# A change to a kernel

A Trainium2 kernel in Tile. Each change is traced through the code before it is run; then its result is given, and at the end why.

## The inputs

From the reference program:

~~~python
kernel_name = 'mk_adj_resnorm_d4_adj_128_860c49'
~~~

The reference program's inputs, by name, type and shape:

~~~text
x: float32 [2708, 128]
adj: float32 [2708, 2708]
L1_gnn_msg_w: float32 [128, 256]
L1_gnn_msg_b: float32 [128]
L1_gnn_upd_w: float32 [128, 256]
L1_gnn_upd_b: float32 [128]
L1_gnn_ln_w: float32 [128]
L1_gnn_ln_b: float32 [128]
L2_gnn_W: float32 [128, 128]
L2_gnn_b: float32 [128]
L2_gnn_gamma: float32 [128]
L2_gnn_beta: float32 [128]
L3_gnn_w1: float32 [4, 128, 128]
L3_gnn_w2: float32 [4, 128, 128]
L3_gnn_a: float32 [4, 128]
L3_gnn_Wlin: float32 [4, 128, 128]
L3_gnn_w: float32 [512, 128]
~~~

## The kernel

This version passes the check below. Parts that the changes do not touch are left out, as marked.

~~~python
from contextlib import ExitStack
import concourse.bass as bass
import concourse.tile as tile
from concourse import mybir
from concourse.bass import ds
from concourse.masks import make_identity
from concourse._compat import with_exitstack
FP = mybir.dt.float32
AF = mybir.ActivationFunctionType
ALU = mybir.AluOpType
AX = mybir.AxisListType
PSUM = bass.MemoryType.PSUM
P = 128
N = 2708
D = 128
NFULL = N // P
NREM = N - NFULL * P
NBLK = NFULL + 1
# ... lines 19 to 33 left out
GROUPS = [(0, SPLIT), (SPLIT, NBLK)]
# ... lines 35 to 49 left out
TAKEN = [0, 1, 2, NFULL, *range(3, 19), 20, 19]
# ... lines 51 to 80 left out
):
    nc = tc.nc
    const = ctx.enter_context(tc.tile_pool(name="const", bufs=1))
    ident = const.tile([P, P], FP, name="ident")
    make_identity(nc, ident)
    x_nat = const.tile([P, NBLK, D + 1], FP, name="x_nat")
    nc.gpsimd.memset(x_nat[:, NFULL, :], 0.0)
    nc.gpsimd.memset(x_nat[:, :, D : D + 1], 1.0)
    for b0, b1 in ((0, 3), (3, NFULL)):
        nc.scalar.dma_start(
            x_nat[:, b0:b1, 0:D], x[b0 * P : b1 * P, :].rearrange("(b p) d -> p b d", p=P)
        )
    nc.scalar.dma_start(x_nat[0:NREM, NFULL, 0:D], x[NFULL * P : N, :])
    xs = x_nat[:, :, 0:D]
    def column(pool, src, name):
        t = pool.tile([P, 1], FP, name=name)
        nc.scalar.dma_start(t, src.unsqueeze(1))
# ... lines 98 to 102 left out
    def over_blocks(row):
        return row.unsqueeze(1).to_broadcast((P, NBLK, D))
    def layernorm(pool, h, dst):
        red = pool.tile([P, NBLK], FP, name="ln_red")
        rstd = pool.tile([P, NBLK], FP, name="ln_rstd")
        sq = pool.tile([P, NBLK, D], FP, name="ln_sq")
        nc.vector.tensor_reduce(red, h, AX.X, ALU.add)
        nc.vector.tensor_scalar(red, red, 1.0 / D, None, ALU.mult)
        nc.vector.tensor_tensor(
            h, h, red.unsqueeze(2).to_broadcast((P, NBLK, D)), ALU.subtract
        )
        nc.scalar.activation(sq, h, AF.Square)
        nc.vector.tensor_reduce(rstd, sq, AX.X, ALU.add)
# ... lines 116 to 118 left out
        nc.vector.tensor_tensor(
            dst, h, rstd.unsqueeze(2).to_broadcast((P, NBLK, D)), ALU.mult
        )
    turn = [0]
    def evacuate(dst, src):
# ... lines 124 to 126 left out
        else:
            nc.scalar.copy(dst, src)
    def transposed_x(pool, psum):
        xt = pool.tile([P, N], FP, name="xt")
        for c0, cw in CHUNKS:
            pt = psum.tile([P, 512], FP, name="pt_x", tag="pt")
            for o in range(0, cw, P):
                n = min(P, cw - o)
                nc.tensor.transpose(
                    pt[:, o : o + n], x_nat[0:n, (c0 + o) // P, 0:D], ident[0:n, 0:n]
                )
            evacuate(xt[:, c0 : c0 + cw], pt[:, 0:cw])
        return xt
    def transposed_weight(pool, psum, src, name):
        raw = pool.tile([P, P], FP, name="raw_w", tag="raw_w", bufs=2)
        nc.scalar.dma_start(raw, src)
        pt = psum.tile([P, 512], FP, name="pt_w", tag="pt")
        nc.tensor.transpose(pt[:, 0:P], raw, ident)
        t = pool.tile([P, P], FP, name=name)
        nc.vector.tensor_copy(t, pt[:, 0:P])
        return t
    def transpose_rows(psum, dst, rows, n):
        for c0, cw in CHUNKS:
            pt = psum.tile([P, 512], FP, name="pt_r", tag="pt")
            pv = pt.rearrange("p (b i) -> p b i", i=P)
            full = cw // P
            for o in range(0, cw, P):
                k = min(P, cw - o)
                nc.tensor.transpose(
                    pv[0:k, o // P, 0:n], rows[0:n, c0 + o : c0 + o + k], ident[0:n, 0:n]
                )
            b0 = c0 // P
            if full:
                evacuate(dst[:, b0 : b0 + full, 0:n], pv[:, 0:full, 0:n])
            if cw % P:
                evacuate(dst[0 : cw % P, b0 + full, 0:n], pv[0 : cw % P, full, 0:n])
    keep = ctx.enter_context(tc.tile_pool(name="keep", bufs=1))
    tables = ctx.enter_context(tc.tile_pool(name="tables", bufs=1, space=bass.MemoryType.DRAM))
# ... lines 165 to 171 stand in the diff
    RW = HD + D + HEADS
    t2_dram = tables.tile([NBLK * P, RW], FP, name="t2_dram")
    ls = keep.tile([P, NBLK, LW], FP, name="ls")
    idx = keep.tile([P, NBLK, SLOTS], I32, name="idx")
    perm = keep.tile([P, NBLK], I32, name="perm")
    flag = keep.tile([P, 1], I32, name="flag")
    wrong = keep.tile([P, NBLK, 5], FP, name="wrong")
    nc.gpsimd.memset(wrong, 0.0)
    lists3 = keep.tile([P, 6, LW], FP, name="lists3")
    nc.gpsimd.memset(lists3, 0.0)
    idx3 = keep.tile([P, CHUNK3[NB3]], I32, name="idx3")
    val3 = keep.tile([P, CHUNK3[NB3]], FP, name="val3")
    rank = keep.tile([P, NBLK], I32, name="rank")
    node3 = keep.tile([P, NB3, 2], FP, name="node3")
    nc.gpsimd.memset(node3, 0.0)
    to3 = keep.tile([P, NB3], I32, name="to3")
    in32 = keep.tile([P, 1], FP, name="in32")
    wrong3 = keep.tile([P, NB3], FP, name="wrong3")
    nc.gpsimd.memset(wrong3, 0.0)
    ones = keep.tile([P, P], FP, name="ones")
    nc.gpsimd.memset(ones, 1.0)
    def natural(dram, b0, b1):
        return dram[b0 * P : b1 * P, :].rearrange("(b p) w -> p b w", p=P)
    def gather(dst, table, index):
# ... lines 196 to 237 left out
    def deviation(small, n, count, h, sums, newton=True):
        var = small.tile([P, 4], FP, name="ln_var")
        junk = small.tile([P, D], BF, name="ln_junk")
        nc.vector.tensor_scalar(sums, sums, -1.0 / D, None, ALU.mult)
        for j in range(count):
            nc.scalar.activation(
                junk[0:n], h[:, j, :], AF.Square, bias=sums[:, j : j + 1],
# ... lines 245 to 255 left out
    def normalised(small, n, count, h, sums, dst, newton=True):
        var = deviation(small, n, count, h, sums, newton)
        for j in range(count):
            nc.vector.tensor_scalar(
                dst[:, j, :], h[:, j, :], sums[:, j : j + 1], var[0:n, j : j + 1],
                ALU.add, ALU.mult,
            )
    def quads():
        parts = [(b, 4) for b in range(0, 20, 4)] + [(20, 1), (21, 1)]
        return [(b, c, BLOCKS[b + c - 1][1]) for b, c in parts]
    graph = ExitStack()
    own_ps = graph.enter_context(tc.tile_pool(name="own_ps", bufs=1, space=PSUM))
    def banks(name):
        return [bank.tile([P, 512], FP, name=f"{name}{i}", tag="bank") for i in range(6)]
    with ExitStack() as layer:
        ring = layer.enter_context(tc.tile_pool(name="ring", bufs=RING))
        work = layer.enter_context(tc.tile_pool(name="work", bufs=1))
        small = layer.enter_context(tc.tile_pool(name="small", bufs=2))
# ... lines 274 to 276 left out
        sums_ps = part.enter_context(tc.tile_pool(name="sums_ps", bufs=7, space=PSUM))
# ... lines 278 to 284 left out
        for t in (k1, k2):
            nc.gpsimd.memset(t[:, NFULL, :], 0.0)
# ... lines 287 to 301 left out
        def weight(src, name):
            raw = small.tile([P, P], FP, name="raw_w")
            nc.sync.dma_start(raw, src)
            pt = own_ps.tile([P, 512], FP, name="pt_w", tag="own")
            nc.tensor.transpose(pt[:, 0:P], raw, ident)
            t = work.tile([P, P], FP, name=name)
            nc.scalar.copy(t, pt[:, 0:P])
            return t
        accs0 = [sums_ps.tile([P, 512], FP, name=f"acc0_{i}", tag="bank") for i in range(7)]
        def acc_parts(jb):
            if jb == NFULL:
# ... lines 313 to 325 left out
        def count_and_sum(b, rows):
            r0, n = BLOCKS[b]
            for jb in sorted(range(NBLK), key=lambda jb: (jb != b, b == 0 or jb != NFULL, jb)):
# ... lines 329 to 396 left out
        def ranking(g):
            b0, b1 = GROUPS[g]
            nb, rows = b1 - b0, min(N, b1 * P) - b0 * P
            key = small.tile([P, nb], FP, name=f"key{g}", bufs=1)
            nkey = small.tile([P, nb], FP, name=f"nkey{g}", bufs=1)
            nc.vector.tensor_scalar(
                nkey, node[:, b0:b1], -1.0, float(b0 * P + rows - 1), ALU.mult, ALU.add
            )
            nc.vector.scalar_tensor_tensor(
                key, cnt[:, b0:b1], 2048.0, nkey, ALU.mult, ALU.add
            )
            nc.vector.tensor_scalar(nkey, key, -1.0, None, ALU.mult)
            pk = own_ps.tile([P, 512], FP, name="pk", tag="own")
            nc.tensor.transpose(pk[0:nb, 0:P], key, ident)
            key_t = small.tile([nb, P], FP, name=f"key_t{g}", bufs=1)
            nc.scalar.copy(key_t, pk[0:nb, 0:P])
            nc.scalar.dma_start(key_dram[b0:b1, :], key_t)
            key_row = work.tile([P, SPLIT, P], FP, name="key_row")
            nc.scalar.dma_start(key_row[:, 0:nb, :], key_dram[b0:b1, :].partition_broadcast(P))
# ... lines 416 to 423 left out
        def ranked(g):
            b0, b1 = GROUPS[g]
            rows = min(N, b1 * P) - b0 * P
            nc.vector.tensor_scalar(
                rank[:, b0:b1], above[g], 0.5, 0.5 * (rows - 1) + b0 * P, ALU.mult, ALU.add
            )
        def lists(b0, b1):
            nb = b1 - b0
# ... lines 432 to 436 left out
            v1 = k1[:, b0:b1, 0 : SLOTS - 1]
            for at, of in ((0, diag), (SLOTS, node), (2 * SLOTS, cnt), (2 * SLOTS + 1, node)):
                nc.scalar.copy(rows[:, :, at], of[:, b0:b1])
            nc.vector.tensor_copy(code, k2[:, b0:b1, 0 : SLOTS - 1])
# ... lines 441 to 455 left out
        def place(b0, b1, rows):
            for b in range(b0, b1):
# ... lines 458 to 460 left out
                for before in placing if b < SPLIT else []:
                    tc.declare_no_dep(
                        did, before, query=mybir.DependencyQuery.ANY_SYNC,
                        reason="each row has a place of its own",
                    )
                placing.append(did)
        def sorted_lists(g):
            b0, b1 = GROUPS[g]
            full = min(b1, NFULL)
            parts = [(b0, full, P)] + ([(NFULL, NBLK, NREM)] if b1 > full else [])
# ... lines 471 to 498 left out
        def spread(b, po, c0):
# ... lines 500 to 502 left out
            for i, k0 in enumerate((0, SLOTS)):
                part = mine.tile([P, g, c], FP, name=f"spread{g}", tag="spread", bufs=2)
                nc.vector.tensor_tensor(
                    part,
                    lists3[:, b % 6, k0 : k0 + c].unsqueeze(1).to_broadcast((P, g, c)),
                    of_row[g].unsqueeze(2).to_broadcast((P, g, c)),
# ... lines 509 to 538 left out
        for g in KINDS:
# ... lines 540 to 544 left out
            of_row[g] = keep.tile([P, g], FP, name=f"of_row{g}")
# ... lines 546 to 548 left out
            of_chunk[g] = keep.tile([P, j, 4], FP, name=f"of_chunk{g}")
            nc.vector.tensor_tensor(
                of_chunk[g], w.unsqueeze(2).to_broadcast((P, j, 4)),
                four.unsqueeze(1).to_broadcast((P, j, 4)), ALU.mult,
# ... lines 553 to 561 left out
        for i in range(RING):
            take(taken.pop(0))
            if i == 1:
                line = adj[0:1, 0:1]
                for b0, count, n in ((0, NFULL, P), (NFULL, 1, NREM)):
# ... lines 567 to 580 left out
        lnb = row_on_all(work, ln_b, "lnb")
        w2_l2 = work.tile([P, D], FP, name="w2_l2")
        nc.scalar.dma_start(w2_l2, l2_w)
        for b in range(SPLIT):
            run(extract(b, rows_of[b]))
            if b == SPLIT - 1:
                run(place(7, SPLIT, lists(7, SPLIT)))
            for _ in range(2 if b == 2 else 1):
                if taken:
                    take(taken.pop(0))
            if b == 7:
                ranking(0)
            if b == SPLIT - 2:
                nc.vector.tensor_scalar(wrong[:, :, 4], diag, 0.0, None, ALU.is_lt)
                ranked(0)
                run(place(0, 7, lists(0, 7)))
        deg = work.tile([P, 24], FP, name="deg")
        zero = work.tile([P, 24], FP, name="deg_zero")
        nc.vector.memset(deg, 1.0)
        for k in range(7):
            nc.vector.tensor_copy(
                deg[:, 3 * k : 3 * k + 3],
                accs0[k][:, 0 : 3 * (D + 1)].rearrange("p (j e) -> p j e", e=D + 1)[:, :, D],
            )
# ... lines 605 to 610 stand in the diff
        nc.vector.tensor_scalar(zero, zero, -1.0, 1.0, ALU.mult, ALU.add)
        nc.vector.tensor_tensor(deg, deg, zero, ALU.mult)
        brief = part.enter_context(tc.tile_pool(name="brief", bufs=3))
        def layer0(b0, count, n):
            h = brief.tile([P, 4, D], FP, name="h0", bufs=5)
            sums = brief.tile([P, 4], FP, name="sums0", bufs=5)
            var = brief.tile([P, 4], FP, name="var0", bufs=5)
            for j in range(count):
                jb = b0 + j
                k, c0, f0, f1 = acc_parts(jb)[0]
                f1 = min(f1, D)
                two = f1 < D
                nc.vector.scalar_tensor_tensor(
                    h[0:n, j, 0:f1], accs0[k][0:n, c0 : c0 + f1], deg[0:n, jb : jb + 1],
                    xs[0:n, jb, 0:f1], ALU.mult, ALU.add,
                    **({} if two else {"accum_out": sums[0:n, j : j + 1]}),
                )
                if two:
                    nc.vector.scalar_tensor_tensor(
                        h[0:n, j, f1:D], tails[0:n, 0:3], deg[0:n, jb : jb + 1],
                        xs[0:n, jb, f1:D], ALU.mult, ALU.add,
                    )
                    nc.vector.tensor_reduce(sums[0:n, j : j + 1], h[0:n, j, :], AX.X, ALU.add)
            sums, v = sums[0:n, 0:count], var[0:n, 0:count]
            nc.vector.tensor_scalar(sums, sums, -1.0 / D, None, ALU.mult)
            for j in range(count):
                junk = small.tile([P, D], BF, name="ln_junk")
                nc.scalar.activation(
                    junk[0:n], h[0:n, j, :], AF.Square, bias=sums[:, j : j + 1],
                    accum_out=v[:, j : j + 1],
                )
            yield
            nc.vector.tensor_scalar(v, v, 1.0 / D, EPS, ALU.mult, ALU.add)
# ... lines 644 to 653 stand in the diff
            yield
# ... lines 655 to 661 stand in the diff
            pm = sums_ps.tile([P, 4, D], FP, name="pm_d", tag="bank")
            for j in range(count):
                nc.tensor.matmul(
# ... lines 665 to 681 stand in the diff
                        did, before, query=mybir.DependencyQuery.ANY_SYNC,
                        reason="each row has a place of its own",
                    )
                known.append(did)
        known = [0]
        running = []
        ranking(1)
        for quad in [(NFULL, 1, NREM), *quads()[:-1]]:
            running.append(layer0(*quad))
            for steps in reversed(list(running)):
                if next(steps, "done") == "done":
                    running.remove(steps)
        ranked(1)
        known[0] = 1
        while running:
            for steps in reversed(list(running)):
                if next(steps, "done") == "done":
                    running.remove(steps)
        sorted_lists(0)
        part.close()
        hand.close()
        msgs = layer.enter_context(tc.tile_pool(name="msgs", bufs=5))
        mine = layer.enter_context(tc.tile_pool(name="mine", bufs=2))
        bank = graph.enter_context(tc.tile_pool(name="bank", bufs=6, space=PSUM))
        tail_ps = graph.enter_context(tc.tile_pool(name="tail_ps", bufs=1, space=PSUM))
        xw = xs
        def own_row(b):
            n = BLOCKS[b][1]
# ... lines 710 to 716 stand in the diff
            n, kk = BLOCKS[b][1], CAPS[b]
            po = own_ps.tile([P, 512], FP, name="own", tag="own")
            x_st, s_ps = mine.tile([P, P], FP, name="x_st"), po[:, P : 2 * P]
            acc = (po[:, 0:P], po[:, 3 * P : 4 * P])
            nc.tensor.transpose(po[:, 0:n], x_s[0:n, 1, :], ident[0:n, 0:n])
            nc.scalar.copy(x_st[:, 0:n], po[:, 0:n])
            nc.tensor.matmul(s_ps[0:n], lhsT=x_st[:, 0:n], rhs=ws_t, start=True, stop=False)
            nc.tensor.matmul(
                s_ps[0:n], lhsT=ones[0:1, 0:n], rhs=msgb[0:1, :], start=False, stop=True
            )
            parts = mine.tile([P, 2, D], FP, name="parts")
            def weigh(k, m):
                last = acc[k % 2][0:n]
                to = parts[0:n, k % 2, :] if k >= kk - 1 else last
                v = ls[0:n, b, k : k + 1]
                if k < 2:
                    nc.vector.tensor_scalar(to, m, v, None, ALU.mult)
                else:
                    nc.vector.scalar_tensor_tensor(to, m, v, last, ALU.mult, ALU.add)
            mk = x_s[0:n, 0, :]
            nc.vector.tensor_tensor(mk, mk, s_ps[0:n], ALU.add)
            nc.scalar.activation(mk, mk, AF.Gelu)
            weigh(0, mk)
            for c0, c1 in chunks_of(kk):
# ... lines 741 to 745 left out
                nc.vector.tensor_tensor(
                    mk, mk, s_ps[0:n].unsqueeze(1).to_broadcast((n, kc, D)), ALU.add
# ... lines 748 to 754 left out
        def update(b, x_s, x_st, parts):
            n = BLOCKS[b][1]
            tp = tail_ps.tile([P, 512], FP, name="tail")
            for i in range(2):
                nc.tensor.matmul(
                    tp[:, 0:n], lhsT=parts[0:n, i, :], rhs=ident[0:n, 0:n],
# ... lines 761 to 765 left out
            nc.scalar.copy(agg_t[:, 0:n], tp[:, 0:n])
            pn = tp[0:n, P : 2 * P]
            nc.tensor.matmul(pn, lhsT=x_st[:, 0:n], rhs=u1_t, start=True, stop=False)
            nc.tensor.matmul(pn, lhsT=ones[0:1, 0:n], rhs=updb[0:1, :], start=False, stop=False)
# ... lines 770 to 772 left out
            sums = mine.tile([P, 2], FP, name="sums1")
            h, s0, s1 = new[0:n, 0, :], sums[0:n, 0:1], sums[0:n, 1:2]
# ... lines 775 to 785 left out
            nc.tensor.transpose(tp[:, 256 : 256 + n], x_n[0:n, 0, :], ident[0:n, 0:n])
            x_nt = mine.tile([P, P], FP, name="x_nt")
            nc.scalar.copy(x_nt[:, 0:n], tp[:, 256 : 256 + n])
            px = tp[0:n, 384:512]
            nc.tensor.matmul(px, lhsT=x_nt[:, 0:n], rhs=w2_l2, start=True, stop=True)
            nc.scalar.copy(xw[0:n, b, :], px)
        def transposed(b, rows, cleared=False):
            r0, n = BLOCKS[b]
            junk = work.tile([P, N], I8, name="junk")
            nc.scalar.activation(
                junk[0:n, :], rows[0:n, :], AF.Relu, scale=-1.0,
                accum_out=wrong[0:n, b, 0:1],
            )
            if cleared:
                back = small.tile([P, P], FP, name="back")
                nc.scalar.activation(back, ident, AF.Copy, scale=diag[:, b : b + 1])
            for j0 in range(0, NBLK, 4):
                count = min(4, NBLK - j0)
                pt = bank.tile([P, 4, P], FP, name="pt_a", tag="bank")
                at = small.tile([P, 4, P], FP, name="at_sb", bufs=3)
                full = min(count, NFULL - j0)
                for j in range(count):
                    c0, m = BLOCKS[j0 + j]
                    if cleared and j0 + j == b:
                        for i, part in enumerate((rows[0:n, c0 : c0 + m], back[0:n, 0:m])):
                            nc.tensor.matmul(
                                pt[0:m, j, 0:n], lhsT=part, rhs=ident[0:n, 0:n],
                                start=(i == 0), stop=(i == 1),
                            )
                    else:
                        nc.tensor.transpose(
                            pt[0:m, j, 0:n], rows[0:n, c0 : c0 + m], ident[0:n, 0:n]
                        )
                for a, e, m in ((0, full, P), (full, count, NREM)):
                    if e > a:
                        nc.scalar.copy(at[0:m, a:e, 0:n], pt[0:m, a:e, 0:n])
                        q0 = (j0 + a) * P
                        nc.sync.dma_start(
                            at_dram[q0 : q0 + (e - a - 1) * P + m, r0 : r0 + n].rearrange(
                                "(b p) i -> p b i", p=m
                            ),
                            at[0:m, a:e, 0:n],
                        )
        accs2 = []
# ... lines 830 to 841 stand in the diff
                    rhs=xw[0:n, b, :],
                    start=(k == 0 and ib % 4 == 0),
                    stop=(k == NBLK - 1 and ib in (3, 7, 11, 15, 19, 20)),
                )
        def searched_again(b):
            rows, (r0, n) = load(b), BLOCKS[b]
            clear_diagonal(rows[0:n, r0 : r0 + n], n)
            return rows
        rows_of[NFULL] = searched_again(NFULL)
        again = list(range(SPLIT))
        ahead = own_row(0)
        left = list(range(SPLIT, NBLK))
        for i, b in enumerate(TURNS):
            if i == SPLIT - 2:
                sorted_lists(1)
            x_s, ahead = ahead, own_row(TURNS[i + 1]) if i + 1 < NBLK else None
            three = beside3(i)
            if i == 2 or i == SPLIT + 1:
                for b3 in beside3(i + 1):
                    load3(b3)
            for b3 in beside3(i + 2) if three or beside3(i + 1) else []:
                load3(b3)
            x_st, agg = messages(b, x_s, three)
            for _ in range(2 if i < 1 else 1):
# ... lines 866 to 878 left out
            if i == 11:
                accs2.extend(banks("acc2_"))
# ... lines 881 to 884 left out
        nc.vector.tensor_tensor(wrong[:, :, 1], wrong[:, :, 1], cnt, ALU.subtract)
        nc.vector.tensor_scalar(wrong[0:NREM, :, 2], high[0:NREM, :], HIGH, None, ALU.is_ge)
        nc.vector.tensor_scalar(
            wrong[:, 0:NFULL, 2], high[:, 0:NFULL], HIGH, None, ALU.is_ge
# ... lines 889 to 893 left out
            accum_out=odd_sum,
        )
        odd3 = work.tile([P, 1], FP, name="odd3")
        nc.vector.tensor_reduce(odd3, wrong3, AX.X, ALU.add)
        nc.vector.tensor_tensor(odd_sum, odd_sum, odd3, ALU.add)
        pw = tail_ps.tile([P, 512], FP, name="pw", tag="tail")
        nc.tensor.matmul(pw[:, 0:1], lhsT=ones, rhs=odd_sum, start=True, stop=True)
        nc.vector.tensor_copy(flag, pw[:, 0:1])
    layer3 = ExitStack()
    ready = layer3.enter_context(tc.tile_pool(name="ready", bufs=1))
    with ExitStack() as layer:
        work = layer.enter_context(tc.tile_pool(name="bn", bufs=1))
        small = layer.enter_context(tc.tile_pool(name="bn_small", bufs=2))
        hb = work.tile([P, NBLK, D], FP, name="hb")
        x2 = work.tile([P, NBLK, D], FP, name="x2")
        nc.sync.dma_start(x2[:, 0:NFULL, :], natural(x2_dram, 0, NFULL))
        nc.sync.dma_start(x2[0:NREM, NFULL, :], x2_dram[NFULL * P : N, :])
        a_all = keep.tile([P, HEADS, D], FP, name="a_all")
        nc.scalar.dma_start(a_all, att.partition_broadcast(P))
        w1_sb = keep.tile([P, HEADS, D], FP, name="w1_s")
        nc.scalar.dma_start(w1_sb, w1.rearrange("h k o -> k h o"))
        w2_sb = work.tile([P, HEADS, D], FP, name="w2_s")
        nc.scalar.dma_start(w2_sb, w2.rearrange("h k o -> k h o"))
        w_a1 = keep.tile([P, HEADS], FP, name="w_a1")
# ... lines 918 to 951 stand in the diff
        nc.vector.reciprocal(scale, scale)
        nc.vector.tensor_tensor(scale, scale, gamma_row, ALU.mult)
        jrow = ready.tile([P, 8], I32, name="jrow")
        nc.gpsimd.iota(jrow, pattern=[[1, 8]], base=0, channel_multiplier=0)
        copies, same, alike, mask = {}, {}, {}, {}
        def masks(g):
            c, js = P // g, 32 // g
            e = g * c
            row_of = small.tile([P, e], I32, name=f"row_of{g}", tag="row_of", bufs=2)
            nc.gpsimd.iota(row_of, pattern=[[1, g], [0, c]], base=0, channel_multiplier=0)
            start = small.tile([P, g], I32, name=f"start{g}", tag="start", bufs=2)
            nc.gpsimd.iota(start, pattern=[[-c, g]], base=0, channel_multiplier=1)
            first = small.tile([P, 8], FP, name="first", bufs=2)
            nc.vector.tensor_scalar(first, jrow, float(-g), in32, ALU.mult, ALU.add)
            copies[g] = ready.tile([P, js, e], FP, name=f"copies{g}")
            for j in range(js):
                nc.vector.tensor_scalar(
                    copies[g][:, j, :], row_of, first[:, j : j + 1], None, ALU.is_equal
                )
            alike[g] = ready.tile([P, e], FP, name=f"alike{g}")
            nc.vector.tensor_reduce(
                alike[g], copies[g].rearrange("p j e -> p e j"), AX.X, ALU.add
            )
            after = small.tile([P, g], FP, name=f"after{g}", tag="after", bufs=2)
            count = small.tile([P, 1], FP, name="count", bufs=2)
# ... lines 977 to 987 left out
        for b0, count, n in quads():
            h = hb[0:n, b0 : b0 + count]
            nc.vector.tensor_tensor(h, h, broad(scale, n, count), ALU.mult)
            nc.vector.tensor_tensor(h, h, broad(beta_row, n, count), ALU.add)
            nc.vector.scalar_tensor_tensor(h, h, 0.2, h, ALU.mult, ALU.max)
            sums = small.tile([P, 4], FP, name="sums2")
            for j in range(count):
                nc.vector.scalar_tensor_tensor(
                    hb[0:n, b0 + j, :], hb[0:n, b0 + j, :], 1.0, x2[0:n, b0 + j, :],
                    ALU.mult, ALU.add, accum_out=sums[0:n, j : j + 1],
                )
            normalised(
                small, n, count, h, sums[0:n, 0:count], xs[0:n, b0 : b0 + count, :],
# ... lines 1001 to 1007 left out
            for b in range(b0, b0 + count):
                did = scatter(x3_dram, rank[0:n, b : b + 1], xs[0:n, b, :])
                for before in sent:
                    tc.declare_no_dep(
                        did, before, query=mybir.DependencyQuery.ANY_SYNC,
                        reason="each row has a place of its own",
                    )
                sent.append(did)
            pt = bank.tile([P, 512], FP, name="pt_x3", tag="bank")
            for j in range(count):
                nc.tensor.transpose(
                    pt[:, j * P : j * P + n], xs[0:n, b0 + j, :], ident[0:n, 0:n]
                )
            xt = small.tile([P, 512], FP, name="xt3")
            nc.scalar.copy(xt[:, 0:w], pt[:, 0:w])
            for j in range(count):
                at = slice(j * P, j * P + n)
                pm = bank.tile([P, 512], FP, name="pm_t", tag="bank")
                nc.tensor.matmul(pm[0:n], lhsT=xt[:, at], rhs=w2_sb, start=True, stop=True)
# ... lines 1027 to 1031 left out
                nc.scalar.copy(row[0:n], pm[0:n])
# ... lines 1033 to 1040 left out
    with ExitStack() as layer:
        work = layer.enter_context(tc.tile_pool(name="s3", bufs=1))
        mine = layer.enter_context(tc.tile_pool(name="s3_mine", bufs=2))
        got = layer.enter_context(tc.tile_pool(name="s3_got", bufs=GOT))
        small = layer.enter_context(tc.tile_pool(name="s3_small", bufs=3))
# ... lines 1046 to 1048 left out
        ps_t = layer.enter_context(tc.tile_pool(name="s3_ps_t", bufs=1, space=PSUM))
        ps_m = layer.enter_context(tc.tile_pool(name="s3_ps_m", bufs=1, space=PSUM))
# ... lines 1051 to 1056 left out
        for hd in range(HEADS):
            raw = small.tile([P, P], FP, name="raw_wl")
            nc.scalar.dma_start(raw, wlin[hd])
            pt = ps_t.tile([P, 512], FP, name="pt_wl", tag="pt")
            nc.tensor.transpose(pt[:, 0:P], raw, ident)
            t = work.tile([P, P], FP, name=f"wlin_s{hd}")
            nc.vector.tensor_copy(t, pt[:, 0:P])
# ... lines 1064 to 1074 left out
        def chosen(w):
            if w == 32:
                return ident
            if w not in picks:
                picks[w] = work.tile([P, 4 * w], FP, name=f"pick{w}")
                nc.scalar.copy(
                    picks[w].rearrange("p (r w) -> p r w", r=4),
                    ident.rearrange("p (r w) -> p r w", r=4)[:, :, 0:w],
# ... lines 1083 to 1093 left out
        own, closing, finishing, preparing, wide, sums_of = {}, [], [], [], [], {}
        few = ps_m.tile([P, 512], FP, name="few_ps")
# ... lines 1096 to 1099 left out
        def wide_bank(name):
            while wide:
                yield
            wide.append(ps_t.tile([P, 512], FP, name=name, tag="pt"))
        def own_terms(b):
            g, jj = BLOCKS3[b]
            e, q = g * (P // g), 4 * jj
            x_o = own[b][0]
            nc.tensor.transpose(turn_ps, x_o, ident)
            yield
            x_ot = mine.tile([P, P], FP, name="x_ot")
            nc.scalar.copy(x_ot, turn_ps)
# ... lines 1112 to 1118 left out
            nc.scalar.copy(x1, p1)
            wide.clear()
            al = mine.tile([P, 32, HEADS], FP, name="al")
            nc.vector.tensor_tensor(
                al[:, 0:q, :],
                own_ps3.unsqueeze(1).to_broadcast((P, q, HEADS)),
                of_chunk[g].rearrange("p j r -> p (j r)")[:, 0:q].unsqueeze(2).to_broadcast(
# ... lines 1126 to 1136 left out
            nc.scalar.copy(
                al_e[0:e, 0:q, :].rearrange("p q h -> p (q h)"), term_ps[0:e, 0 : q * HEADS]
            )
            own[b] = (x_o, x1, al_e)
        def repeated(b, j, g4):
# ... lines 1142 to 1145 left out
            for r in range(4):
                rows = slice(32 * r, 32 * r + 32)
                nc.tensor.matmul(
                    z3[0:e, r, :] if r < 3 else z1[0:e],
                    lhsT=copies[g][rows, j, :], rhs=own[b][1][rows, :],
                    start=True, stop=r < 3, skip_group_check=r == 3,
                )
            nc.tensor.matmul(
                z1[0:e], lhsT=ident[0:e, 0:e], rhs=g4[0:e, 3, 0:HD],
# ... lines 1155 to 1164 left out
        def products(e, g4, count):
            z = g4[0:e, 0:count, 0:HD]
            nc.vector.scalar_tensor_tensor(
                z, z, 0.0, a_ps[0:e].unsqueeze(1).to_broadcast((e, count, HD)), ALU.max, ALU.mult
# ... lines 1169 to 1177 left out
        def rest(b, js, g4s, sc):
            g, jj = BLOCKS3[b]
            x_o, _, al = own[b]
# ... lines 1181 to 1187 left out
            nc.scalar.activation(s, s, AF.Tanh, scale=0.125)
            nc.scalar.activation(s, s, AF.Exp, scale=8.0)
            yield
            c0 = CHUNK3[b] + 4 * js[0]
            nc.vector.tensor_tensor(
                s, s, val3[0:e, c0 : c0 + k].unsqueeze(2).to_broadcast((e, k, HEADS)), ALU.mult
# ... lines 1194 to 1204 left out
            nc.vector.tensor_tensor(
                wm[0:e, 0:k],
                mask[g][0:e].unsqueeze(1).unsqueeze(3).to_broadcast((e, k, g, HEADS)),
                s.unsqueeze(2).to_broadcast((e, k, g, HEADS)),
# ... lines 1209 to 1224 left out
        def finish(b, po, x_o):
# ... lines 1226 to 1228 left out
            nc.scalar.copy(
# ... lines 1230 to 1241 left out
            nc.scalar.activation(lin[:, :, 0:n], pl[:, :, 0:n], AF.Copy, scale=0.01)
# ... lines 1243 to 1264 left out
            for b0, b1 in TOGETHER3:
                if b1 - 1 == b:
                    yield from normalised3(b0, b1)
        def normalised3(b0, b1):
            sums, v = sums3[:, b0:b1], var3[:, b0:b1]
            nc.vector.tensor_scalar(sums, sums, -1.0 / D, None, ALU.mult)
            yield
            for b in range(b0, b1):
                n = 4 * BLOCKS3[b][0] * BLOCKS3[b][1]
                junk = small.tile([P, D], FP, name="ln_junk")
                nc.scalar.activation(
                    junk[0:n], y[0:n, b, :], AF.Square, bias=sums3[0:n, b : b + 1],
# ... lines 1277 to 1280 left out
            for _ in rsqrt(small, P, b1 - b0, v):
                pass
            yield
            for b in range(b0, b1):
# ... lines 1285 to 1296 left out
        def prepare(b):
            own[b] = (own_rows(b),)
# ... lines 1299 to 1301 left out
        quads = [(b, j) for b, (_, jj) in enumerate(BLOCKS3) for j in range(jj)]
        gathered = {}
        def fetch(i):
            b, j = quads[i]
# ... lines 1306 to 1312 left out
        ahead = repeated(*quads[0], gathered[0])
        for i, (b, j) in enumerate(quads):
# ... lines 1315 to 1324 left out
            if i + 1 < len(quads):
# ... lines 1326 to 1330 left out
            if i + 1 < len(quads):
                while quads[i + 1][0] not in own or len(own[quads[i + 1][0]]) < 3:
                    step()
                ahead = repeated(*quads[i + 1], gathered[i + 1])
# ... lines 1335 to 1346 left out
    def dense_layers():
        nc.scalar.dma_start(
            x_nat[:, 0:NFULL, 0:D], x[0 : NFULL * P, :].rearrange("(b p) d -> p b d", p=P)
        )
        nc.scalar.dma_start(x_nat[0:NREM, NFULL, 0:D], x[NFULL * P : N, :])
        with ExitStack() as layer:
# ... lines 1353 to 1355 left out
            psum = layer.enter_context(tc.tile_pool(name="l0_ps", bufs=4, space=PSUM))
            h = work.tile([P, NBLK, D], FP, name="h0")
            nc.gpsimd.memset(h[:, NFULL, :], 0.0)
            for e0 in range(0, N, 2 * P):
                ew = min(2 * P, N - e0)
                panel = panels.tile([P, NBLK, 2 * P], FP, name="panel")
                nc.sync.dma_start(
                    panel[:, 0:NFULL, 0:ew],
                    adj[0 : NFULL * P, e0 : e0 + ew].rearrange("(b p) e -> p b e", p=P),
                )
                nc.sync.dma_start(panel[0:NREM, NFULL, 0:ew], adj[NFULL * P : N, e0 : e0 + ew])
                for o in range(0, ew, P):
# ... lines 1368 to 1378 left out
                    deg = small.tile([P, 4], FP, name="deg")
                    nc.vector.tensor_copy(deg[0:m, 0:1], acc[0:m, D : D + 1])
                    nc.vector.tensor_scalar(
                        deg[0:m, 1:2], deg[0:m, 0:1], 0.0, None, ALU.is_equal
                    )
                    nc.vector.tensor_scalar(
                        deg[0:m, 2:3], deg[0:m, 1:2], -1.0, 1.0, ALU.mult, ALU.add
                    )
                    nc.vector.tensor_tensor(
                        deg[0:m, 3:4], deg[0:m, 0:1], deg[0:m, 1:2], ALU.add
                    )
                    nc.vector.reciprocal(deg[0:m, 3:4], deg[0:m, 3:4])
                    nc.vector.tensor_tensor(
                        deg[0:m, 3:4], deg[0:m, 3:4], deg[0:m, 2:3], ALU.mult
                    )
                    nc.vector.scalar_tensor_tensor(
                        h[0:m, eb, :],
                        acc[0:m, 0:D],
                        deg[0:m, 3:4],
# ... lines 1398 to 1402 left out
        with ExitStack() as layer:
            work = layer.enter_context(tc.tile_pool(name="l1", bufs=1))
            dram = layer.enter_context(
                tc.tile_pool(name="l1_dram", bufs=1, space=bass.MemoryType.DRAM)
# ... lines 1407 to 1410 left out
            with ExitStack() as part:
                prep = part.enter_context(tc.tile_pool(name="l1_prep", bufs=1))
                psum = part.enter_context(tc.tile_pool(name="l1_ps0", bufs=4, space=PSUM))
# ... lines 1414 to 1424 left out
                nc.gpsimd.memset(d_nat[:, NFULL, :], 0.0)
                for b, (r0, n) in enumerate(BLOCKS):
                    pm = psum.tile([P, 2, D], FP, name="pm", tag="pm")
                    nc.tensor.matmul(
                        pm[0:n, 0, :], lhsT=xt[:, r0 : r0 + n], rhs=ws_t, start=True, stop=True
                    )
                    nc.tensor.matmul(
                        pm[0:n, 1, :], lhsT=xt[:, r0 : r0 + n], rhs=wd_t, start=True, stop=True
                    )
                    nc.vector.tensor_tensor(s_nat[0:n, b, :], pm[0:n, 0, :], msgb[0:n, :], ALU.add)
                    nc.vector.tensor_copy(d_nat[0:n, b, :], pm[0:n, 1, :])
                nc.sync.dma_start(
                    s_dram[0 : NFULL * P, :].rearrange("(b p) d -> p b d", p=P),
                    s_nat[:, 0:NFULL, :],
                )
                nc.sync.dma_start(s_dram[NFULL * P : N, :], s_nat[0:NREM, NFULL, :])
            with ExitStack() as part:
                loads = part.enter_context(tc.tile_pool(name="l1_loads", bufs=2))
                pair = part.enter_context(tc.tile_pool(name="l1_pair", bufs=5))
                psum = part.enter_context(tc.tile_pool(name="l1_ps1", bufs=2, space=PSUM))
# ... lines 1445 to 1452 left out
                def message_block(rows, cols, n):
                    quads = 4 if n == P else 1
                    per = n // quads
# ... lines 1456 to 1458 left out
                    nc.gpsimd.memset(adj_t[:, NFULL, :], 0.0)
                    transpose_rows(psum, adj_t, adj_rows, n)
                    acc = psum.tile([P, D], FP, name="acc1")
                    s_rows = s_dram[rows, :].rearrange("(q r) d -> q r d", q=quads)
                    nz = 0
                    for r0 in range(0, per, RC):
                        s_all = loads.tile([P, 4, RC, D], FP, name="s_all")
                        nc.sync.dma_start(
                            s_all[:, 0:quads],
                            s_rows[:, r0 : r0 + RC, :].partition_broadcast(P),
                        )
                        for r in range(r0, r0 + RC):
                            ms, ws = [], []
                            for q in range(quads):
# ... lines 1473 to 1488 left out
                            for b in range(NBLK):
                                for q in range(quads):
# ... lines 1491 to 1498 left out
                with tc.For_i(0, NFULL, UNROLL) as ib:
                    for u in range(UNROLL):
                        span = ds((ib + u) * P, P)
                        message_block(span, span, P)
                message_block(
                    slice(NFULL * P, N), slice(NFULL * D, NFULL * D + D), NREM
                )
            with ExitStack() as part:
                tail = part.enter_context(tc.tile_pool(name="l1_tail", bufs=1))
                psum = part.enter_context(tc.tile_pool(name="l1_ps2", bufs=3, space=PSUM))
                new = tail.tile([P, NBLK, D], FP, name="new")
                nc.gpsimd.memset(new[:, NFULL, :], 0.0)
                for b, (r0, n) in enumerate(BLOCKS):
                    pt = psum.tile([P, 512], FP, name="pt_a", tag="pt")
                    nc.tensor.transpose(pt[:, 0:n], agg[0:n, b, :], ident[0:n, 0:n])
                    agg_t = tail.tile([P, P], FP, name="agg_t", bufs=3)
                    nc.scalar.copy(agg_t[:, 0:n], pt[:, 0:n])
# ... lines 1516 to 1530 left out
        with ExitStack() as layer:
# ... lines 1532 to 1538 left out
            psum = layer.enter_context(tc.tile_pool(name="l2_ps", bufs=3, space=PSUM))
            with ExitStack() as part:
# ... lines 1541 to 1543 left out
                xw = work.tile([P, NBLK, D], FP, name="xw")
                for b, (r0, n) in enumerate(BLOCKS):
                    pm = psum.tile([P, 512], FP, name="pm2", tag="acc2", bufs=2)
                    nc.tensor.matmul(
                        pm[0:n, 0:D], lhsT=xt[:, r0 : r0 + n], rhs=w_sb, start=True, stop=True
                    )
                    evacuate(xw[0:n, b, :], pm[0:n, 0:D])
                for c0, cw in CHUNKS:
# ... lines 1552 to 1558 left out
                    for b, (j0, k) in enumerate(BLOCKS):
                        pt = psum.tile([P, 512], FP, name="pt2", tag="pt")
                        for o, n, t in rows:
                            nc.tensor.transpose(
                                pt[0:k, o : o + n], t[0:n, j0 : j0 + k], ident[0:n, 0:n]
                            )
                        a_t = cols_pool.tile([P, 512], FP, name="a_t")
                        evacuate(a_t[0:k, 0:cw], pt[0:k, 0:cw])
                        nc.tensor.matmul(
                            acc[:, 0:cw],
                            lhsT=xw[0:k, b, :],
# ... lines 1570 to 1576 left out
            with ExitStack() as part:
                tail = part.enter_context(tc.tile_pool(name="l2_tail", bufs=1))
                mean = tail.tile([P, 1], FP, name="bn_mean")
                var = tail.tile([P, 1], FP, name="bn_var")
                sq = tail.tile([P, N], FP, name="bn_sq")
                nc.vector.tensor_reduce(mean, h_t, AX.X, ALU.add)
                nc.vector.tensor_scalar(mean, mean, 1.0 / N, None, ALU.mult)
                nc.vector.tensor_scalar(h_t, h_t, mean, None, ALU.subtract)
                nc.scalar.activation(sq, h_t, AF.Square)
                nc.vector.tensor_reduce(var, sq, AX.X, ALU.add)
# ... lines 1587 to 1593 left out
                nc.gpsimd.memset(h[:, NFULL, :], 0.0)
                for b, (r0, n) in enumerate(BLOCKS):
                    pt = psum.tile([P, 512], FP, name="pt_h", tag="pt")
                    nc.tensor.transpose(pt[0:n, 0:D], h_t[:, r0 : r0 + n], ident)
                    nc.vector.tensor_tensor(h[0:n, b, :], pt[0:n, 0:D], xs[0:n, b, :], ALU.add)
                layernorm(tail, h, xs)
        with ExitStack() as layer:
            work = layer.enter_context(tc.tile_pool(name="l3", bufs=1))
            y = work.tile([P, NBLK, D], FP, name="y")
            nc.gpsimd.memset(y[:, NFULL, :], 0.0)
# ... lines 1604 to 1612 left out
            with ExitStack() as part:
                prep = part.enter_context(tc.tile_pool(name="l3_prep", bufs=1))
                psum = part.enter_context(tc.tile_pool(name="l3_ps0", bufs=3, space=PSUM))
# ... lines 1616 to 1629 left out
                for hd in range(HEADS):
                    for c0, cw in CHUNKS:
                        pm = psum.tile([P, 512], FP, name="pm3")
                        nc.tensor.matmul(
                            pm[:, 0:cw],
# ... lines 1635 to 1639 left out
                        evacuate(x2t[:, hd, c0 : c0 + cw], pm[:, 0:cw])
            with ExitStack() as part:
# ... lines 1642 to 1646 left out
                ps_t = part.enter_context(tc.tile_pool(name="l3_ps_t", bufs=1, space=PSUM))
                y_flat = y.rearrange("p b d -> p (b d)")
                nrelu = [0]
                def scores(state, hd, finish_before):
                    n, quads, per = state["n"], state["quads"], state["per"]
# ... lines 1652 to 1655 left out
                    for c, (c0, cw) in enumerate(CHUNKS):
                        for q in range(quads):
# ... lines 1658 to 1664 left out
                    for r in range(per):
# ... lines 1666 to 1668 left out
                        for q in range(quads):
# ... lines 1670 to 1681 left out
                        for c, (c0, cw) in enumerate(CHUNKS):
                            for q in range(quads):
# ... lines 1684 to 1691 left out
                    for c, (c0, cw) in enumerate(CHUNKS):
                        nc.scalar.activation(
# ... lines 1694 to 1697 left out
                            scale=0.125,
                        )
                    nc.scalar.activation(p[0:n, :], p[0:n, :], AF.Exp, scale=8.0)
                    nc.vector.tensor_tensor(p[0:n, :], p[0:n, :], state["adj"][0:n, :], ALU.mult)
                    return p
                def attend(state, hd, p):
# ... lines 1704 to 1719 left out
                    pt = ps_t.tile([P, 512], FP, name="pt_o", tag="pt")
                    nc.tensor.transpose(pt[:, 0:n], o[0:n, :], ident[0:n, 0:n])
                    o_t = small.tile([P, P], FP, name="o_t")
                    nc.vector.tensor_copy(o_t[:, 0:n], pt[:, 0:n])
# ... lines 1724 to 1731 left out
                        py = ps_t.tile([P, 512], FP, name="py", tag="po")
# ... lines 1733 to 1741 left out
                def begin(rows, cols, n):
                    quads = 4 if n == P else 1
# ... lines 1744 to 1772 left out
                    return {
                        "n": n, "quads": quads, "per": n // quads, "adj": adj_rows,
# ... lines 1775 to 1784 left out
                with tc.For_i(0, NFULL, UNROLL) as ib:
                    spans = [ds((ib + u) * P, P) for u in range(UNROLL)]
                    attention_blocks([(s, s, P) for s in spans])
                attention_blocks(
                    [(slice(NFULL * P, N), slice(NFULL * D, NFULL * D + D), NREM)]
                )
            with ExitStack() as part:
                tail = part.enter_context(tc.tile_pool(name="l3_tail", bufs=1))
                nc.vector.tensor_tensor(y, y, xs, ALU.add)
                layernorm(tail, y, y)
                nc.sync.dma_start(
                    out[0 : NFULL * P, :].rearrange("(b p) d -> p b d", p=P), y[:, 0:NFULL, :]
                )
                nc.sync.dma_start(out[NFULL * P : N, :], y[0:NREM, NFULL, :])
# ... lines 1799 to 1834 left out
~~~

## The check

Each version is built for the chip and then run in the instruction-level simulator with its race detector on. The run must end, and the outputs must be finite and agree with the reference within bounds. A version can fail by a data race, a semaphore race, a deadlock, NaN or inf, wrong values, a read of memory that it has not written, or a refusal by the build. The simulator fills memory that was never written with NaN and refuses most reads of bytes that still belong to an earlier tile. Tile gives a tile its slot at its first write; tiles of one tag take their slots in the order in which the code first writes them, while other ready work may be reordered; a deadlock over slots is found when the kernel is built.

## Change 1, to the kernel above

~~~diff
--- before.py
+++ after.py
@@ -165,7 +165,8 @@
     key_dram = tables.tile([NBLK, P], FP, name="key_dram")
     lists_dram = tables.tile([NBLK * P, LW], FP, name="lists_dram")
     d_dram = tables.tile([NBLK * P, D], FP, name="d_dram")
-    dx_dram = tables.tile([NBLK * P, 2 * D], FP, name="dx_dram")
+    DX = 2 * D + 1
+    dx_dram = tables.tile([NBLK * P, DX], FP, name="dx_dram")
     at_dram = tables.tile([NBLK * P, N], FP, name="at_dram")
     x2_dram = tables.tile([NBLK * P, D], FP, name="x2_dram")
     x3_dram = tables.tile([NBLK * P, D], FP, name="x3_dram")
@@ -605,6 +606,8 @@
         tails = work.tile([P, 4], FP, name="tails")
         nc.vector.tensor_copy(tails[0:NREM], accs0[1][0:NREM, 3 * (D + 1) : 3 * (D + 1) + 4])
         nc.vector.tensor_copy(deg[0:NREM, NFULL : NFULL + 1], tails[0:NREM, 3:4])
+        column_sums = work.tile([P, 24], FP, name="column_sums")
+        nc.vector.tensor_copy(column_sums, deg)
         nc.vector.tensor_scalar(zero, deg, 0.0, None, ALU.is_equal)
         nc.vector.tensor_tensor(deg, deg, zero, ALU.add)
         nc.vector.reciprocal(deg, deg)
@@ -644,10 +647,10 @@
             nc.scalar.activation(v, v, AF.Sqrt)
             yield
             nc.vector.reciprocal(v, v)
-            dx = brief.tile([P, count, 2, D], FP, name=f"dx{count}", bufs=3 if count > 1 else 2)
+            dx = brief.tile([P, count, DX], FP, name=f"dx{count}", bufs=3 if count > 1 else 2)
             for j in range(count):
                 nc.vector.tensor_scalar(
-                    dx[0:n, j, 1, :], h[0:n, j, :], sums[:, j : j + 1], v[:, j : j + 1],
+                    dx[0:n, j, D : 2 * D], h[0:n, j, :], sums[:, j : j + 1], v[:, j : j + 1],
                     ALU.add, ALU.mult,
                 )
             w = (count - 1) * P + n
@@ -655,7 +658,7 @@
             pt = sums_ps.tile([P, 512], FP, name="pt_x1", tag="bank")
             for j in range(count):
                 nc.tensor.transpose(
-                    pt[:, j * P : j * P + n], dx[0:n, j, 1, :], ident[0:n, 0:n]
+                    pt[:, j * P : j * P + n], dx[0:n, j, D : 2 * D], ident[0:n, 0:n]
                 )
             xt = brief.tile([P, 512], FP, name="xt1")
             nc.scalar.copy(xt[:, 0:w], pt[:, 0:w])
@@ -665,17 +668,20 @@
                     pm[0:n, j, :], lhsT=xt[:, j * P : j * P + n], rhs=wd_t, start=True, stop=True
                 )
             yield
-            nc.scalar.copy(dx[0:n, :, 0, :], pm[0:n, 0:count])
+            nc.scalar.copy(dx[0:n, :, 0:D], pm[0:n, 0:count])
+            nc.gpsimd.tensor_copy(
+                dx[0:n, :, 2 * D : DX], column_sums[0:n, b0 : b0 + count].unsqueeze(2)
+            )
             nc.sync.dma_start(
                 d_dram[b0 * P : b0 * P + w, :].rearrange("(b p) w -> p b w", p=n),
-                dx[0:n, :, 0, :],
+                dx[0:n, :, 0:D],
             )
             while b0 + count > SPLIT and 1 not in known:
                 yield
             for j in range(count):
                 did = scatter(
                     dx_dram, rank[0:n, b0 + j : b0 + j + 1],
-                    dx[0:n, j].rearrange("p t d -> p (t d)"),
+                    dx[0:n, j, :],
                 )
                 for before in known[1:]:
                     tc.declare_no_dep(
@@ -710,7 +716,7 @@
             x_s = mine.tile([P, 2, D], FP, name="x_s", bufs=3)
             nc.sync.dma_start(
                 x_s[0:n],
-                dx_dram[b * P : b * P + n, :].rearrange("p (t d) -> p t d", t=2),
+                dx_dram[b * P : b * P + n, 0 : 2 * D].rearrange("p (t d) -> p t d", t=2),
             )
             return x_s
         def messages(b, x_s, three):
@@ -830,12 +836,27 @@
         b_row = row_on_all(keep, l2_b, "b_row")
         gamma_row = row_on_all(keep, gamma, "gamma_row")
         beta_row = row_on_all(keep, beta, "beta_row")
+        column_sum = keep.tile([P, NBLK], FP, name="column_sum")
+        for b0, b1, n in ((0, NFULL, P), (NFULL, NBLK, NREM)):
+            nc.sync.dma_start(
+                column_sum[0:n, b0:b1],
+                dx_dram[b0 * P : b0 * P + (b1 - b0 - 1) * P + n, 2 * D : DX].rearrange(
+                    "(b p) o -> p (b o)", p=n
+                ),
+            )
         def layer2(k):
             b, n = TURNS[k], BLOCKS[TURNS[k]][1]
             at = ring.tile([P, N], FP, name="at_rows", tag="rows")
             gather(at[0:n, :], at_dram, perm[0:n, b : b + 1])
+            weighed = small.tile([P, P], FP, name="weighed")
+            nc.scalar.activation(weighed, ones, AF.Copy, scale=column_sum[:, b : b + 1])
             for ib in range(NBLK) if k == 0 else ORDER:
                 i0, m = BLOCKS[ib]
+                if ib == 21:
+                    nc.tensor.matmul(
+                        accs2[5][:, 2 * D : 3 * D], lhsT=weighed[0:n], rhs=xw[0:n, b, :],
+                        start=False, stop=False,
+                    )
                 nc.tensor.matmul(
                     accs2[ib // 4][0:m, (ib % 4) * D : (ib % 4 + 1) * D],
                     lhsT=at[0:n, i0 : i0 + m],
@@ -918,34 +939,30 @@
         w_a2 = work.tile([P, HEADS], FP, name="w_a2")
         def broad(row, n, count):
             return row[0:n].unsqueeze(1).to_broadcast((n, count, D))
-        ps_m = own_ps.tile([P, 512], FP, name="ps_m", tag="own")
         ps_v = tail_ps.tile([P, 512], FP, name="ps_v", tag="tail")
+        mean = work.tile([P, D], FP, name="bn_mean")
+        scale = work.tile([P, D], FP, name="bn_scale")
+        shift = work.tile([P, D], FP, name="bn_shift")
+        nc.vector.scalar_tensor_tensor(
+            mean, accs2[5][:, 2 * D : 3 * D], 1.0 / N, b_row, ALU.mult, ALU.add
+        )
+        nc.vector.tensor_tensor(shift, b_row, mean, ALU.subtract)
         for b0, count, n in quads():
             a = accs2[b0 // 4].rearrange("p (j d) -> p j d", d=D)[0:n, b0 % 4 : b0 % 4 + count]
-            nc.vector.tensor_tensor(hb[0:n, b0 : b0 + count], a, broad(b_row, n, count), ALU.add)
-            for b in range(b0, b0 + count):
+            h = hb[0:n, b0 : b0 + count]
+            sq = small.tile([P, 4, D], FP, name="bn_sq")
+            nc.vector.tensor_tensor(h, a, broad(shift, n, count), ALU.add)
+            nc.scalar.activation(sq[0:n, 0:count], h, AF.Square)
+            for j in range(count):
                 nc.tensor.matmul(
-                    ps_m[:, 0:D], lhsT=ones[0:n, :], rhs=hb[0:n, b, :],
-                    start=(b == 0), stop=(b == NBLK - 1),
+                    ps_v[:, 0:D], lhsT=ones[0:n, :], rhs=sq[0:n, j, :],
+                    start=(b0 + j == 0), stop=(b0 + j == NBLK - 1),
                 )
         for w, wa in ((w2_sb, w_a2), (w1_sb, w_a1)):
             prod = small.tile([P, HEADS, D], FP, name="w_prod")
             nc.vector.tensor_tensor(prod, w, a_all, ALU.mult)
             nc.vector.tensor_reduce(wa, prod, AX.X, ALU.add)
             nc.vector.tensor_scalar(wa, wa, 0.01, None, ALU.mult)
-        mean = work.tile([P, D], FP, name="bn_mean")
-        scale = work.tile([P, D], FP, name="bn_scale")
-        nc.vector.tensor_scalar(mean, ps_m[:, 0:D], 1.0 / N, None, ALU.mult)
-        for b0, count, n in quads():
-            h = hb[0:n, b0 : b0 + count]
-            sq = small.tile([P, 4, D], FP, name="bn_sq")
-            nc.vector.tensor_tensor(h, h, broad(mean, n, count), ALU.subtract)
-            nc.scalar.activation(sq[0:n, 0:count], h, AF.Square)
-            for j in range(count):
-                nc.tensor.matmul(
-                    ps_v[:, 0:D], lhsT=ones[0:n, :], rhs=sq[0:n, j, :],
-                    start=(b0 + j == 0), stop=(b0 + j == NBLK - 1),
-                )
         sent = []
         nc.vector.tensor_scalar(scale, ps_v[:, 0:D], 1.0 / N, EPS, ALU.mult, ALU.add)
         nc.scalar.activation(scale, scale, AF.Sqrt)
~~~

### Trace

1. The hunks in order.
   - `dx_dram` grows from 256 to `DX = 257` columns.
   - `column_sums` [P, 24] in `work` copies `deg` before the zero fix and the reciprocal.
   - `dx` becomes [P, count, DX], and the normalised half moves to `D : 2 * D`.
   - The transposes read that same slice.
   - `nc.scalar.copy` fills `0:D`, a new `nc.gpsimd.tensor_copy` fills column 256, and `d_dram` and `scatter` take the new slices.
   - `own_row` reads `0 : 2 * D`.
   - `column_sum` [P, NBLK] in `keep` is loaded by two DMAs from column 256. `layer2` makes `weighed` [P, P] (pool `small`) and adds a matmul into `accs2[5][:, 256:384]`.
   - The batch norm drops `ps_m` (tag `own`), takes its mean from that bank, adds `shift`, and merges two loops into one.

2. Constants: N = 2708, NFULL = 21, NREM = 2708 - 2688 = 20, NBLK = 22. The quads are (0,4), (4,4), (8,4), (12,4), (16,4), (20,1), (21,1).

3. Who writes `column_sums`? `nc.vector.memset(deg, 1.0)` covers all 24 columns. Seven copies, k = 0 to 6, fill columns 0 to 20, and the tails copy fills rows 0:20 of column 21. The new copy follows on the same engine with the same tile as its source, and Tile tracks that read after write. The following `nc.vector.tensor_tensor(deg, deg, zero, ALU.add)` and reciprocal come later in the code, so the copy holds raw sums. This closes.

4. Is `dx` fully written before the scatter? For quad (0,4), n = 128, the Vector op writes columns 128:256 for j = 0 to 3, `nc.scalar.copy` writes 0:128 for all j, and the GpSimd copy writes 256 for all j from `column_sums[0:128, 0:4]`. For (21,1), n = 20, each write covers rows 0:20, and so does the scatter. GpSimd touches SBUF only here, so the Trainium skill's PSUM prohibition (the PSUM page) is not met. `scatter` itself is left out, but its source row and its table row are both 257 wide.

5. Does `own_row` still read the right values? Columns 0:128 hold the `wd_t` product and 128:256 the normalised x, as before; `0 : 2 * D` with t=2 splits them at 128. This closes.

6. Meaning of the column sum: bank `accs0` accumulates the ones column `x_nat[:, :, D]`, giving a sum for each adjacency column. `layer2` has `lhsT=at[...]`, `rhs=xw[0:n, b, :]`, so summing its output over all rows weighs each `xw` row by the sum of its `at` row, which is the adjacency column sum. `count_and_sum` is partly left out. The scatter puts the sum at the node's rank, the order in which `own_row` takes its rows. The mean is then column sum over N plus `b_row`, `shift = b_row - mean`, and a + shift is the centred value. The algebra closes on the printed lines.

7. Bank 5: ib = 20 uses columns 0:128 with `start` at k = 0, and ib = 21 uses 128:256 with rows 0:20. The new matmul uses 256:384 on 128 partitions. At k = 0 the order is 0 to 21, so block 20 with m = 128 clears the bits of the whole bank on all four quadrants first. The new matmul, `start=False`, then overwrites at k = 0 and adds later. The Trainium skill's PSUM page states that clearing is per bank and quadrant, so nothing stale is added. `ORDER` is left out. The 2 KiB bank holds 512 columns, so 384 fits.

8. Batch norm: the `scalar_tensor_tensor` for `mean` has one PSUM input. `shift` uses SBUF only. `hb` is written for n rows per quad and the Square reads the same n rows. `ps_v` starts at b0 + j = 0 and stops at 21. Removing `ps_m` removes one allocation of tag `own` and the wait for its reader; no printed line reads `ps_m` afterwards. This closes.

9. The load of `column_sum`: trip one has b0 = 0, b1 = 21, n = 128. It reads DRAM rows 0 to 0 + 20·128 + 128 = 2688 and writes `column_sum[0:128, 0:21]`. Trip two has b0 = 21, b1 = 22, n = 20. It reads rows 2688 to 2708 and writes `column_sum[0:20, 21:22]`. The DMAs follow the scatters of every quad in the code, and the DRAM tile is tracked. Each written DRAM row comes from the two rank groups.

10. Who writes `column_sum[20:128, 21]`? No printed added line does: the tile has no memset, unlike `node3`, `lists3` or `wrong` beside it, and the two DMAs are its writers. Does any reader touch those rows? `nc.scalar.activation(weighed, ones, AF.Copy, scale=column_sum[:, b : b + 1])` takes all 128 partitions, with no `0:n`.

11. Trips of `layer2(k)`: for a block such as b = 0, n = 128, column 0 is full and the scale is defined. For the block with b = 21, n = 20, the scale operand is `column_sum[:, 21:22]`, of which 108 partitions have no writer. `TURNS` is left out, but `own_row(TURNS[i + 1])` runs up to NBLK entries and the stop is at `k == NBLK - 1`, so 22 turns cover the 22 blocks, 21 among them.

12. Does the slice `lhsT=weighed[0:n]` save it? It keeps rows 20 to 127 of `weighed` out of the matmul, so the final sums would not use them. The ScalarE instruction still reads the scale on every partition; the Trainium skill describes it as a per-partition pointer operand. The read itself is of unwritten bytes, NaN by the fill, or bytes of an earlier tile, and 1.0 times that NaN goes into `weighed`. The suspicion stands.

13. The dependency order does not help: on every schedule the activation for b = 21 comes after the two DMAs and still finds 108 partitions without data. `weighed` is otherwise legal: SBUF in, SBUF out, a [P, 1] scale.

14. Weighing: bank 5, the new column of `dx` and the mean algebra hold. The certain fault is the full-partition read of `column_sum` column 21, written for 20 rows only. It is met when the turn for block 21 runs, before any output is formed. The expected forecast is a refusal for a read of unwritten memory; its other face is a NaN on the way in `weighed`.

Verdict before the run: it reads memory that it has not written, or goes out of bounds (chance of passing: 8 in 100).

### Result

The version read memory that it had not written, or went out of bounds.

~~~text
RuntimeError: Attempt to read data for sbuf tensor column_sum_1994 (id: 292) accessed memory that's partially uninitialized
~~~

## Trying a fix

Steps 10 to 12 found this. The message's `column_sum_1994` is the `column_sum` tile, partially uninitialized: column 21 has rows 0:20 only. The activation into `weighed` must read and write just the n rows that `lhsT=weighed[0:n]` uses.

~~~diff
--- before.py
+++ after.py
@@ -850,5 +850,7 @@
             gather(at[0:n, :], at_dram, perm[0:n, b : b + 1])
             weighed = small.tile([P, P], FP, name="weighed")
-            nc.scalar.activation(weighed, ones, AF.Copy, scale=column_sum[:, b : b + 1])
+            nc.scalar.activation(
+                weighed[0:n], ones[0:n], AF.Copy, scale=column_sum[0:n, b : b + 1]
+            )
             for ib in range(NBLK) if k == 0 else ORDER:
                 i0, m = BLOCKS[ib]
~~~

For block 21 the scale, input and output now cover rows 0:20, which the second DMA writes; the other blocks keep all 128 rows. The matmul reads the same n rows, so its result is unchanged. No tile, slot or PSUM column is added. What remains is a fault hidden behind the first: the left-out `ORDER` and its treatment of bank 5, the 257-column scatter, or rounding in the new mean. These look sound on the printed lines. Chance of passing: 85 in 100.

The patched version passed the check.

The run confirms that cutting `weighed`, `ones` and the scale to `0:n` ends the refusal, and that the version built on it passes; it was not run on a chip. The patch cures the fault: the unwritten rows are no longer read. It gives up no overlap and no part of the change. Filling `column_sum` by a memset before its two DMAs would be another place to mend, at the price of one more write.

## Why change 1 failed

The deciding rule is the check's refusal of a read of bytes that were never written. It applies to what an instruction reads, whatever a later instruction then uses. Before the change neither the short tile nor its reader existed, and the matmul of `layer2` took only `0:n` rows.

On a chip (not run) the results would likely be unharmed. The matmul takes `lhsT=weighed[0:n]`, so rows 20 to 127 feed no sum, and the ScalarE page describes the scale as a per-partition operand. Only the checker objects.

The trace in hindsight. The forecast was right, and by the real cause. Steps 10 and 11 decided it: two writers, a short last column, and a reader with no `0:n`. Step 12 rightly found that `lhsT=weighed[0:n]` guards the sums but not the read.

Step 11 rested partly on `TURNS` and the callers of `layer2`, which are left out; the message settles that block 21 is reached. Step 7 left `ORDER` open and step 4 the body of `scatter`; the failing run does not settle them, but the patched version, which keeps both, passed in the simulator. Step 14's other face, a NaN in `weighed`, did not occur: the read was refused first. No second fault was named, and the passing run showed none.

To carry over. When a change adds a tile whose last column or block is written for fewer rows than the others, check that every reader of that part is cut to the written rows, or that the other rows are written before it; slicing the result afterwards does not excuse the full-partition read.
